# A change to a kernel

A Trainium2 kernel in Tile for eight cores. Each change is traced through the code before it is run; then its result is given, and at the end why.

## The inputs

From the reference program:

~~~python
kernel_name = 'mk_seq_postln_d1_jaxref_r4_d4c86f'
_drawn_inputs = setup_float32
def setup_float32(seed: int=0):
    np.random.seed(seed)
    _w = jnp.asarray
    def _L0_attn_setup():
        import jax, jax.numpy as jnp
        import numpy as np
        B, T, D = (2, 512, 1024)
        H = 32
        HKV = 1
        HD = D // H
        key = jax.random.key(0)
        ks = jax.random.split(key, 9)
        s = lambda fan_in: 1.0 / np.sqrt(fan_in)
        return {'x': jax.random.normal(ks[0], (B, T, D), dtype=jnp.float32), 'wq_w': jax.random.normal(ks[1], (H * HD, D), dtype=jnp.float32) * s(D), 'wq_b': jax.random.normal(ks[2], (H * HD,), dtype=jnp.float32) * 0.02, 'wk_w': jax.random.normal(ks[3], (HKV * HD, D), dtype=jnp.float32) * s(D), 'wk_b': jax.random.normal(ks[4], (HKV * HD,), dtype=jnp.float32) * 0.02, 'wv_w': jax.random.normal(ks[5], (HKV * HD, D), dtype=jnp.float32) * s(D), 'wv_b': jax.random.normal(ks[6], (HKV * HD,), dtype=jnp.float32) * 0.02, 'wo_w': jax.random.normal(ks[7], (D, H * HD), dtype=jnp.float32) * s(H * HD), 'wo_b': jax.random.normal(ks[8], (D,), dtype=jnp.float32) * 0.02}
    _L0_attn_in = _L0_attn_setup()
    def _L0_ffn_setup():
        import jax, jax.numpy as jnp
        import numpy as np
        FP8_MAX = 448.0
        EPS = 1e-12
        key = jax.random.key(0)
        kx, kw = jax.random.split(key)
        x = jax.random.normal(kx, (8, 512, 1024), dtype=jnp.float32)
        weight = jax.random.normal(kw, (1024, 1024), dtype=jnp.float32) * 0.02
        return {'x': x, 'weight': weight}
    _L0_ffn_in = _L0_ffn_setup()
    _d = {'L0_attn_x': _L0_attn_in['x'], 'L0_attn_wq_w': _L0_attn_in['wq_w'], 'L0_attn_wq_b': _L0_attn_in['wq_b'], 'L0_attn_wk_w': _L0_attn_in['wk_w'], 'L0_attn_wk_b': _L0_attn_in['wk_b'], 'L0_attn_wv_w': _L0_attn_in['wv_w'], 'L0_attn_wv_b': _L0_attn_in['wv_b'], 'L0_attn_wo_w': _L0_attn_in['wo_w'], 'L0_attn_wo_b': _L0_attn_in['wo_b'], 'L0_ffn_weight': _L0_ffn_in['weight']}
    _x0 = _d['L0_attn_x']
    _d['L0_attn_x'] = jax.random.normal(jax.random.fold_in(jax.random.key(0), 1), (2, 2048, 1024), dtype=_x0.dtype)
    del _x0
    return _d
def setup_float32(seed=0):
    import zlib
    import numpy as np
    out = dict(_drawn_inputs(seed))
    spreads = {}
    factors = {'L0_attn_wq_b': 31.818, 'L0_attn_wk_b': 64.0, 'L0_attn_wo_b': 3.015}
    for name, (base, spread) in spreads.items():
        noise = np.random.default_rng([zlib.crc32(name.encode()), seed]).standard_normal(out[name].shape)
        drawn = base * np.exp(spread * noise) if base else spread * noise
        out[name] = jnp.asarray(drawn.astype(out[name].dtype))
    for name, factor in factors.items():
        out[name] = (out[name] * factor).astype(out[name].dtype)
    return out
def setup_inputs():
    return {k: jnp.asarray(v).astype(jnp.bfloat16) for k, v in setup_float32(0).items()}
~~~

## The kernel

This version passes the check below.

~~~python
from concourse import bass, mybir
from concourse.libnrt import PhysicalAddress, get_dma_mask_from_physical
from concourse.replica_groups import logical_to_physical_core_id
BF = mybir.dt.bfloat16
F32 = mybir.dt.float32
ACTF = mybir.ActivationFunctionType
ALU = mybir.AluOpType
ENG = mybir.EngineType
AX = mybir.AxisListType
D, H, HD, NT = 1024, 32, 32, 512
EPS = 1e-5
PE_NS = 1 / 1.95
TILES = [3, 1, 0, 2]
ALL8 = [list(range(8))]
def input_shard_spec():
    eight = ("core_a", "core_b", "hbm")
    return {"L0_attn_x": ("core_a", None, None),
            "L0_attn_wo_w": (None, eight)}
def kernel(tc, ins, outs):
    nc = tc.nc
    PSUM = bass.MemoryType.PSUM
    with tc.tile_pool(name="const", bufs=1) as cp, \
         tc.tile_pool(name="pt", bufs=5) as ptp, \
         tc.tile_pool(name="work", bufs=2) as wp, \
         tc.tile_pool(name="ps_s", bufs=2, space=PSUM) as ps_s, \
         tc.tile_pool(name="ps_a", bufs=1, space=PSUM) as ps_a, \
         tc.tile_pool(name="ps_m", bufs=1, space=PSUM) as ps_m, \
         tc.manual_schedule(engines={ENG.PE, ENG.Activation, ENG.DVE, ENG.Pool, ENG.SP}):
        body(tc, nc, ins, outs[0], cp, ptp, wp, ps_s, ps_a, ps_m)
def body(tc, nc, ins, out, cp, ptp, wp, ps_s, ps_a, ps_m):
    startup = tc.tile_pool(name="startup", bufs=1)
    sp = startup.__enter__()
    x = ins["L0_attn_x"]
    wq, bq = ins["L0_attn_wq_w"], ins["L0_attn_wq_b"]
    wk, bk = ins["L0_attn_wk_w"], ins["L0_attn_wk_b"]
    wv, bv = ins["L0_attn_wv_w"], ins["L0_attn_wv_b"]
    wo, bo = ins["L0_attn_wo_w"], ins["L0_attn_wo_b"]
    wf = ins["L0_ffn_weight"]
    def after(dma, dep, why):
        tc.add_manual_dep(dma.ins, dep.ins.name,
                          mybir.DependencyInfo(mybir.DependencyClass.Sync, mybir.DependencyReason.DATA), reason=why)
    pid_s = nc.sync.partition_id()
    c_s = nc.sync.snap(pid_s % 4)
    wkvn = sp.tile([64, D], BF, name="wkvn")
    nc.scalar.dma_start(out=wkvn[0:32, :], in_=wk[:, :])
    nc.scalar.dma_start(out=wkvn[32:64, :], in_=wv[:, :])
    xr = x[0].rearrange("(j c) d -> c j d", c=4)
    xnat = sp.tile([128, 4, D], BF, name="xnat")
    for a in range(4):
        nc.sync.dma_start(out=xnat[:, a, :],
                          in_=xr[bass.ds(c_s, 1), a * 128:(a + 1) * 128, :].rearrange("o j d -> (o j) d"))
    wqn = sp.tile([128, 3, D], BF, name="wqn")
    nc.sync.dma_start(out=wqn[:, 0:2, :], in_=wq[0:256, :].rearrange("(h p) d -> p h d", p=128))
    nc.sync.dma_start(out=wqn[:, 2, :], in_=wq[bass.ds(pid_s * 128, 128), :])
    bnat = sp.tile([32, 128], BF, name="bnat")
    ident = cp.tile([128, 128], BF, name="ident")
    ones = cp.tile([128, 512], BF, name="ones")
    nc.vector.memset(ones[:], 1.0)
    nc.vector.memset(ident[:], 1.0)
    nc.vector.memset(bnat[:], 0.0)
    row = lambda b: b[:].rearrange("(o p) -> o p", o=1)
    nc.scalar.dma_start(out=bnat[16:17, 0:32], in_=row(bk))
    nc.scalar.dma_start(out=bnat[16:17, 32:64], in_=row(bv))
    nc.scalar.dma_start(out=bnat[0:8, :], in_=bq[:].rearrange("(h p) -> h p", p=128))
    nc.scalar.dma_start(out=bnat[8:16, :], in_=bo[:].rearrange("(h p) -> h p", p=128))
    nc.scalar.preload_act_table_set("natural_log_exp_and_others")
    nc.gpsimd.affine_select(out=ident[:], in_=ident[:], pattern=[[-1, 128]], compare_op=ALU.is_equal,
                            fill=0.0, base=0, channel_multiplier=1)
    m4 = sp.tile([32, 4, 128], BF, name="m4")
    nc.vector.memset(m4[:], 1.0)
    nc.gpsimd.affine_select(out=m4[:].rearrange("j c (e i) -> j c e i", e=4),
                            in_=m4[:].rearrange("j c (e i) -> j c e i", e=4),
                            pattern=[[1, 4], [-1, 4], [-4, 32]], compare_op=ALU.is_ge,
                            fill=0.0, base=0, channel_multiplier=4)
    pd = [cp.tile([128, 4, 4, 4, 128], BF, name=f"pd{i}") for i in range(2)]
    def zero_pd(eng, i):
        for e in range(1, 4):
            eng.memset(pd[i][:, e, :, :, 0:32 * e], 0.0)
    zero_pd(nc.gpsimd, 0)
    pid_v = nc.vector.partition_id()
    c_v = nc.vector.snap(pid_v % 4)
    b_v = nc.vector.snap(pid_v // 4)
    msel = sp.tile([32, 128], BF, name="msel")
    nc.vector.tensor_copy(msel[:], m4[:, bass.ds(c_v, 1), :].rearrange("j o p -> j (o p)"))
    warm = ps_s.tile([128, 512], F32, name="warm", tag="s")
    def warmup(n):
        for i in range(n):
            nc.tensor.matmul(warm[:], ones[:, 0:128], ones[:], start=True, stop=True)
    warmup(8)
    wkvT = sp.tile([128, 8, 64], BF, name="wkvT")
    biasT = cp.tile([128, 32], F32, name="biasT")
    mask = cp.tile([128, 32], BF, name="mask")
    pt = ps_a.tile([128, 8, 64], BF, name="tpa", tag="a")
    for d in range(8):
        nc.tensor.transpose(pt[:, d, :], wkvn[:, d * 128:(d + 1) * 128], ident[0:64, 0:64])
    nc.vector.tensor_copy(wkvT[:], pt[:])
    warmup(4)
    xT = sp.tile([128, 8, NT], BF, name="xT")
    kvl = sp.tile([64, NT], BF, name="kvl")
    pkv = ps_m.tile([64, 512], F32, name="pkv", tag="m")
    tps = []
    def kv_mm(a):
        cs = slice(a * 128, (a + 1) * 128)
        for d in range(8):
            nc.tensor.matmul(pkv[:, cs], wkvT[:, d, :], xT[:, d, cs], start=(d == 0), stop=(d == 7))
    tp1 = ps_s.tile([128, 3, 8, 128], BF, name="tp", tag="s")
    tp2 = None
    for a in range(4):
        if a == 3:
            tp2 = ps_s.tile([128, 3, 8, 128], BF, name="tp2", tag="s")
        pt = tp1[:, a, :, :] if a < 3 else tp2[:, 0, :, :]
        for d in range(8):
            nc.tensor.transpose(pt[:, d, :], xnat[:, a, d * 128:(d + 1) * 128], ident[:])
        cs = slice(a * 128, (a + 1) * 128)
        nc.vector.tensor_copy(xT[:, 0:5, cs], pt[:, 0:5, :])
        nc.scalar.copy(xT[:, 5:8, cs], pt[:, 5:8, :])
        if a:
            kv_mm(a - 1)
        else:
            warmup(2)
        if a == 3:
            pt = ps_a.tile([128, 64], BF, name="tpb", tag="a")
            nc.tensor.transpose(pt[:, 0:32], bnat[:], ident[0:32, 0:32])
            nc.tensor.transpose(pt[:, 32:64], msel[:], ident[0:32, 0:32])
            nc.vector.tensor_copy(biasT[:], pt[:, 0:32])
            nc.vector.tensor_copy(mask[:], pt[:, 32:64])
    kv_mm(3)
    kv_evac = nc.vector.tensor_scalar(kvl[:], pkv[:], biasT[0:64, 16:17], None, op0=ALU.add)
    wqTl = sp.tile([128, 3, 8, 128], BF, name="wqTl")
    tq = [ps_a.tile([128, 8, 128], BF, name="tpq", tag="a")[:], tp2[:, 1, :, :], tp2[:, 2, :, :]]
    for k in (0, 2, 1):
        for d in range(8):
            nc.tensor.transpose(tq[k][:, d, :], wqn[:, k, d * 128:(d + 1) * 128], ident[:])
        (nc.scalar.copy if k == 1 else nc.vector.tensor_copy)(wqTl[:, k, :, :], tq[k])
    wqT = sp.tile([128, 8, 8, 128], BF, name="wqT")
    kva = sp.tile([64, 8, NT], BF, name="kva")
    with tc.collective(replica_groups=ALL8, shared_outs=[wqT[:], kva[:]], sems=2) as cc:
        s0, s1 = cc.sems
        i0 = cc.remote_dma_broadcast_einops(kva[:], kvl[:], remote_sem=s0, repeat="R p f -> S p R f")
        i1 = cc.remote_dma_broadcast_einops(wqT[:].rearrange("p r d h -> p r (d h)"),
                                            wqTl[:, 2, :, :].rearrange("p d h -> p (d h)"),
                                            remote_sem=s1, repeat="R p f -> S p R f")
        cc.wait_inc(s0, i0, acquire=[kva[:]])
        cc.wait_inc(s1, i1, acquire=[wqT[:]])
    qT = cp.tile([128, 8, NT], BF, name="qT")
    xbT = cp.tile([128, 8, NT], BF, name="xbT")
    kT = cp.tile([128, 16, 4, 32], BF, name="kT")
    vT = sp.tile([32, 16, 4, 32], BF, name="vT")
    vv = cp.tile([128, 16, 33], BF, name="vv")
    nc.vector.memset(vv[:, :, 32:33], 1.0)
    def pieces(mms, per, hold):
        out_, cur, cols, first = [], [], 0, True
        for i, (c, f) in enumerate(mms):
            cur.append(f)
            cols += c
            if cols >= per or i == len(mms) - 1:
                lastp = i == len(mms) - 1
                out_.append((cols * PE_NS, first, hold if lastp else 0, (lambda fs=cur: [f() for f in fs])))
                cur, cols, first = [], 0, False
        return out_
    def run(items):
        for it in items:
            it[3]()
    def q_items(h):
        st = {}
        def mm(d):
            if d == 0:
                pool, tag = (ps_a, "a") if h == 1 else (ps_m, "m")
                st["pq"] = pool.tile([128, 512], F32, name="pk", tag=tag)
            nc.tensor.matmul(st["pq"][:], wqTl[:, h, d, :] if h < 2 else wqT[:, h, d, :], xT[:, d, :], start=(d == 0), stop=(d == 7))
            if d == 7:
                nc.vector.tensor_scalar(qT[:, h, :], st["pq"][:], biasT[:, h:h + 1], None, op0=ALU.add)
        return pieces([(512, lambda d=d: mm(d)) for d in range(8)], 1024, 900)
    woT = cp.tile([128, 8, D], BF, name="woT")
    def wo_items():
        st = {}
        def tr(d):
            if d == 0:
                st["p"] = ps_m.tile([128, 8, 128], BF, name="tpo", tag="m")
            nc.tensor.transpose(st["p"][:, d, :], won[:, d, :], ident[:])
            if d == 7:
                woS = sp.tile([128, D], BF, name="woS")
                woC = sp.tile([128, D], BF, name="woC")
                sm = sp.tile([128, 2], F32, name="wsum")
                nc.vector.tensor_copy(woS[:], st["p"][:].rearrange("p d h -> p (d h)"))
                nc.vector.reduce_sum(sm[:, 0:1], woS[:], axis=AX.X)
                nc.vector.tensor_scalar(sm[:, 1:2], sm[:, 0:1], 1.0 / D, None, op0=ALU.mult)
                nc.vector.tensor_scalar(woC[:], woS[:], sm[:, 1:2], None, op0=ALU.subtract)
                with tc.collective(replica_groups=ALL8, shared_outs=[woT[:]], sems=1) as cc:
                    (recv,) = cc.sems
                    inc = cc.remote_dma_broadcast_einops(woT[:], woC[:], remote_sem=recv, repeat="R p f -> S p R f")
                    cc.wait_inc(recv, inc, acquire=[woT[:]])
        return pieces([(128, lambda d=d: tr(d)) for d in range(8)], 1024, 900)
    def xmean_pre(eng=None):
        for o in range(8):
            nc.gpsimd.tensor_scalar(xbT[:, o, :], xT[:, o, :], biasT[:, 8 + o:9 + o], None, op0=ALU.add)
        xs = sp.tile([128, NT], F32, name="xs")
        nc.gpsimd.tensor_tensor(xs[:], xbT[:, 0, :], xbT[:, 1, :], op=ALU.add)
        for o in range(2, 8):
            nc.gpsimd.tensor_tensor(xs[:], xs[:], xbT[:, o, :], op=ALU.add)
        xs16 = sp.tile([128, 2, NT], BF, name="xs16")
        nc.gpsimd.tensor_copy(xs16[:, 0, :], xs[:])
        nc.gpsimd.tensor_tensor(xs16[:, 1, :], xs[:], xs16[:, 0, :], op=ALU.subtract)
        return xs16
    def xmean_items():
        def f():
            p = ps_m.tile([128, 512], F32, name="pk", tag="m")
            for k in range(2):
                nc.tensor.matmul(p[:], ones[:, 0:128], xs16[:, k, :], start=(k == 0), stop=(k == 1))
            xm = sp.tile([128, NT], BF, name="xm")
            nc.vector.tensor_scalar(xm[:], p[:], 1.0 / D, None, op0=ALU.mult)
            for o in range(8):
                nc.gpsimd.tensor_tensor(xbT[:, o, :], xbT[:, o, :], xm[:], op=ALU.subtract)
        return [(525.0, True, 900, f)]
    delayed = []
    now = [0]
    def delay(n, f):
        delayed.append((now[0] + n, f))
    def post_items(t, A):
        qs = slice(t * 128, (t + 1) * 128)
        AT = wp.tile([128, 8, 128], BF, name="AT", tag="AT")
        hT = wp.tile([128, 8, 128], BF, name="hT", tag="hT")
        hs = wp.tile([128, 8, 128], BF, name="hs", tag="hs")
        u = wp.tile([128, D], F32, name="u", tag="u")
        bs = wp.tile([128, 2, 6], F32, name="bs", tag="bs")
        s = wp.tile([128, 8], F32, name="sm", tag="sm")
        st = {}
        def tr(h):
            if h == 0:
                st["p"] = ps_m.tile([128, 8, 128], BF, name="tpt", tag="m")
            nc.tensor.transpose(st["p"][:, h, :], A[:, h * 128:(h + 1) * 128], ident[:])
            if h == 7:
                nc.vector.tensor_copy(AT[:], st["p"][:])
        def wom(ob, k, h):
            o = ob * 4 + k
            if k == 0 and h == 0:
                st["p"] = ps_m.tile([128, 4, 128], F32, name="pk", tag="m")
            nc.tensor.matmul(st["p"][:, k, :], woT[:, h, o * 128:(o + 1) * 128], AT[:, h, :],
                             start=(h == 0), stop=(h == 7))
            if k == 3 and h == 7:
                os = slice(ob * 4, ob * 4 + 4)
                nc.vector.tensor_tensor(hT[:, os, :], st["p"][:], xbT[:, os, qs], op=ALU.add)
                nc.gpsimd.tensor_tensor(hs[:, os, :], hT[:, os, :], hT[:, os, :], op=ALU.mult)
        def half(n, i):
            if i == 0:
                st["p"] = ps_m.tile([128, 512], F32, name="pk", tag="m")
            p = st["p"]
            if i < 8:
                nc.tensor.matmul(p[:], hT[:, i, :], wfn[:, i, n * 512:(n + 1) * 512],
                                 start=(i == 0), stop=False, skip_group_check=True)
            else:
                d = i - 8
                nc.tensor.matmul(p[:, d * 128:(d + 1) * 128], hT[:, 4 * n + d, :], ident[:],
                                 start=False, stop=(d == 3), skip_group_check=True)
            if i == 11:
                us = u[:, n * 512:(n + 1) * 512]
                nc.vector.tensor_copy(us, p[:])
                nc.vector.bn_stats(bs[:, n, :], us)
        def stats():
            ps = ps_m.tile([128, 1], F32, name="pst", tag="m")
            for d in range(8):
                nc.tensor.matmul(ps[:], hs[:, d, :], ones[:, 0:1], start=(d == 0), stop=(d == 7))
            nc.vector.tensor_scalar(s[:, 0:1], ps[:], 1.0 / D, EPS, op0=ALU.mult, op1=ALU.add)
        def fin():
            mv = wp.tile([128, 2], F32, name="mv", tag="mv")
            nc.vector.bn_aggr(mv[:], bs[:])
            nc.vector.scalar_tensor_tensor(s[:, 1:2], s[:, 0:1], EPS, mv[:, 1:2], op0=ALU.mult, op1=ALU.add)
            def act():
                nc.scalar.activation(s[:, 2:3], s[:, 1:2], ACTF.Ln)
                nc.scalar.activation(s[:, 3:4], s[:, 2:3], ACTF.Exp, scale=-0.5)
                y = wp.tile([128, D], BF, name="y", tag="y")
                nc.vector.tensor_scalar(y[:], u[:], mv[:, 0:1], s[:, 3:4], op0=ALU.subtract, op1=ALU.mult)
                send(y, t * 128)
            delay(2, act)
        ffn = lambda n: pieces([(512 if i < 8 else 128, lambda i=i: half(n, i)) for i in range(12)], 1024, 1400)
        items = pieces([(128, lambda h=h: tr(h)) for h in range(8)], 1024, 900)
        for ob in range(2):
            items += pieces([(128, lambda k=k, h=h, ob=ob: wom(ob, k, h)) for k in range(4) for h in range(8)],
                            1024, 900)
        return items + ffn(0) + [(8 * 25.0, True, 400, stats)] + ffn(1) + [(0.0, False, 0, fin)]
    sender = {}
    def open_sends():
        late = sender["pool"] = tc.tile_pool(name="late", bufs=1)
        lp = late.__enter__()
        land = []
        for i, t in enumerate(TILES):
            if i < 2:
                land.append(nc.dram_tensor(f"land{i}", [8, 128, D], BF)[:].rearrange("r p d -> p r d"))
            else:
                land.append(lp.tile([128, 8, D], BF, name=f"ya{i}")[:])
        sender["land"] = land
        sender["cm"] = tc.collective(replica_groups=ALL8, shared_outs=land, sems=len(TILES))
        sender["cc"] = sender["cm"].__enter__()
        sender["n"] = 0
    def close_sends():
        sender["cm"].__exit__(None, None, None)
        sender["pool"].__exit__(None, None, None)
    def send(y, j0):
        if not sender:
            startup.__exit__(None, None, None)
            open_sends()
        cc, i = sender["cc"], sender["n"]
        sender["n"] += 1
        ya, recv = sender["land"][i], cc.sems[i]
        for arm in tc.SwitchCoreId([ENG.Pool]):
            rank = arm.logical % 8
            phys = [logical_to_physical_core_id(arm.logical - rank + r, arm.node_id_4, trn_type="TRN2")
                    for r in range(8)]
            masks = [get_dma_mask_from_physical(phys[r], phys[0]) for r in range(8)]
            if rank:
                to = PhysicalAddress.from_phys(phys[0], node_id=arm.node_id_4)
                cc.remote_dma(ya[:, rank, :], y[:], remote_sem=recv, pid=to.pnc, routing_id=to.rid,
                              dma_engine_mask=masks[rank])
            else:
                if i == 0:
                    cc.wait_entry_barrier(synchronizes=[ya])
                cc.wait_inc(recv, sum(bin(m).count("1") for m in masks[1:]), acquire=[ya])
        with tc.If(pid_s == 0):
            for b in range(2):
                o = out[b].rearrange("(j c) d -> j c d", c=4)[j0:j0 + 128, :, :]
                if b == 0:
                    nc.sync.dma_start(out=o[:, 0:1, :], in_=y[:].unsqueeze(1))
                nc.sync.dma_start(out=o[:, 1 - b:4, :], in_=ya[:, 3 * b + 1:4 * b + 4, :])
    def spread(dst, p0, n0, n1):
        src = kva[p0:p0 + 32, bass.ds(b_v * 4, 4), n0 * 32:n1 * 32].rearrange("p e (n i) -> p n e i", i=32)
        return nc.vector.tensor_copy(dst[:, n0:n1, :, :], src)
    spreads = [spread(kT[32 * g:32 * g + 32], 0, 0, 2) for g in range(4)]
    first_spread = spreads[0]
    run(q_items(0))
    run(q_items(1))
    for g in range(4):
        spread(kT[32 * g:32 * g + 32], 0, 2, 16)
    spread(vT[:], 32, 0, 16)
    wfn = cp.tile([128, 8, D], BF, name="wfn")
    won = sp.tile([128, 8, 128], BF, name="won")
    dma = nc.sync.dma_start(out=won[:], in_=wo[:, :].rearrange("(k p) c -> p k c", p=128))
    after(dma, first_spread, "let the exchanges go first")
    for i in range(4):
        nc.sync.dma_start(out=wfn[:, 2 * i:2 * i + 2, :],
                          in_=wf[256 * i:256 * (i + 1), :].rearrange("(k p) n -> p k n", p=128))
    zero_pd(nc.gpsimd, 1)
    xs16 = xmean_pre()
    units = []
    avgroups = []
    def full_units(t, o):
        ids = []
        for m in range(2 * t):
            ids.append([])
            for g in range(4):
                ids[-1].append(len(units))
                units.append(dict(kind=("f",), g=g, w=512, hg=2 * o + 1,
                                  mm=[(2 * m + k, 2 * o, 2, t * 128, 128, k * 256) for k in range(2)]))
        return ids
    pdn = [0]
    def diag_units(t, pr):
        buf = pdn[0] % 2
        pdn[0] += 1
        ids = {}
        for e, parts in ((0, ((0, 0),)), (1, ((1, 0),)), (2, ((2, 0), (3, 256)))):
            for g in range(4):
                for ee, _ in parts:
                    ids.setdefault(ee, []).append(len(units))
                units.append(dict(kind=("d", e, buf, pr, t), g=g, w=[512, 384, 384][e], hg=4 * pr + 3,
                                  parts=parts,
                                  mm=[(4 * t + ee, 4 * pr, 4, t * 128 + 32 * ee, 128 - 32 * ee, off)
                                      for ee, off in parts]))
        return buf, ids
    for t in TILES:
        for pr in range(2):
            o = 2 * pr
            f0 = full_units(t, o)
            buf, dg = diag_units(t, pr)
            f1 = full_units(t, o + 1)
            for oo, fu in ((o, f0), (o + 1, f1)):
                seq = []
                df = [("d", e, buf, dg[e]) for e in range(4)]
                ff = [("f", m, fu[m]) for m in range(2 * t)]
                seq = ff + df if oo == o else df + ff
                for i, q in enumerate(seq):
                    avgroups.append(dict(t=t, o=oo, q=q, first=i == 0, last=i == len(seq) - 1,
                                         need=max(q[-1])))
    triples = [list(range(i, min(i + 3, len(units)))) for i in range(0, len(units), 3)]
    def emit_s(tr):
        s = ps_s.tile([128, 3, 512], F32, name="s", tag="s")
        for k in range(2):
            for si, ui in enumerate(tr):
                U = units[ui]
                if k < len(U["mm"]):
                    kb, h0, nh, q0, w, off = U["mm"][k]
                    g = U["g"]
                    nc.tensor.matmul(s[:, si, off:off + nh * w], kT[32 * g:32 * g + 32, kb, :, :].rearrange("p c i -> p (c i)"),
                                     qT[32 * g:32 * g + 32, h0:h0 + nh, q0:q0 + w], start=True, stop=True)
        return s
    SC = float(HD) ** -0.5
    masks = []
    def emit_exp(tr, s):
        p = None
        ns = 0.0
        i = 0
        while i < len(tr):
            U = units[tr[i]]
            j = i
            while j < len(tr) and units[tr[j]]["kind"] == U["kind"]:
                j += 1
            if U["kind"][0] == "f":
                if p is None:
                    p = ptp.tile([128, 3, 512], BF, name="p", tag="p")
                nc.scalar.activation(p[:, i:j, :], s[:, i:j, :], ACTF.Exp, scale=SC)
                for a in range(i, j):
                    units[tr[a]]["loc"] = (p, a)
                ns += (j - i) * 512 / 1.2 + 51
            else:
                buf = U["kind"][2]
                g0 = U["g"]
                for ee, off in U["parts"]:
                    w = 128 - 32 * ee
                    dst = pd[buf][:, ee, g0:g0 + j - i, :, :]
                    nc.scalar.activation(dst[:, :, :, 32 * ee:128],
                                         s[:, i:j, off:off + 4 * w].rearrange("p n (h q) -> p n h q", h=4),
                                         ACTF.Exp, scale=SC)
                    dm = dst[:, :, :, 32 * ee:32 * ee + 32].rearrange("p n h q -> p (n h) q")
                    masks.append((dm, 4 * (j - i)))
                    ns += (j - i) * 4 * w / 1.2 + 51
            i = j
        return ns
    avt = {}
    At = {}
    def emit_av(G):
        t, o = G["t"], G["o"]
        if G["first"]:
            avt[0] = ps_a.tile([128, 8, 33], F32, name="av", tag="a")
            if o == 0:
                At[t] = wp.tile([128, D], BF, name="A", tag="A")
        a = avt[0]
        q = G["q"]
        lst = []
        if q[0] == "f":
            for k in range(2):
                for g in range(4):
                    p, sl = units[q[2][g]]["loc"]
                    for hl in range(2):
                        lst.append((hl * 4 + g, 2 * q[1] + k, p[:, sl, (k * 2 + hl) * 128:(k * 2 + hl) * 128 + 128]))
        else:
            e, buf = q[1], q[2]
            for g in range(4):
                for hl in range(2):
                    lst.append((hl * 4 + g, 4 * t + e, pd[buf][:, e, g, (o % 2) * 2 + hl, :]))
        for i, (h, kb, lhs) in enumerate(lst):
            nc.tensor.matmul(a[:, h, :], lhs, vv[:, kb, :], start=G["first"] and i == 0, stop=G["last"],
                             skip_group_check=True)
        if G["last"]:
            rc = wp.tile([128, 8], F32, name="rc", tag="rc")
            nc.vector.reciprocal(rc[:], a[:, :, 32])
            nc.vector.tensor_tensor(At[t][:, o * 256:(o + 1) * 256].rearrange("p (h e) -> p h e", e=32), a[:, :, 0:32],
                                    rc[:].unsqueeze(2).to_broadcast([128, 8, 32]), op=ALU.mult)
            if o == 3:
                fill.extend(post_items(t, At[t]))
        return len(lst) * 25.0
    fill = []
    qdone = [1]
    def qmark(h):
        def f():
            qdone[0] = h
        return (0.0, False, 0, f)
    for h in range(2, 8):
        fill.extend(q_items(h) + [qmark(h)])
        if h == 3:
            fill.extend(wo_items())
    fill.extend(xmean_items())
    clk = dict(pe=0.0, dve=0.0, misc=0.0, av=0.0)
    def on_dve(ready, cost):
        clk["dve"] = max(clk["dve"], ready) + cost
        return clk["dve"]
    def do_fill(it):
        c, need, hold, f = it
        if need:
            clk["pe"] = max(clk["pe"], clk["misc"])
        f()
        clk["pe"] += c
        if hold:
            clk["misc"] = on_dve(clk["pe"] + 250, hold) + 100
    def need_q(tr):
        h = max(units[u]["hg"] for u in tr)
        while qdone[0] < h:
            do_fill(fill.pop(0))
    N = len(triples)
    stiles = {0: emit_s(triples[0]), 1: emit_s(triples[1])}
    pv = ps_m.tile([128, 16, 32], BF, name="pv", tag="m")
    for n in range(16):
        nc.tensor.transpose(pv[:, n, :], vT[:, n, :, :].rearrange("p c i -> p (c i)"), ident[0:32, 0:32])
    nc.vector.tensor_copy(vv[:, :, 0:32], pv[:])
    act_end = 500.0
    sready = {0: 0.0, 1: 400.0}
    clk["pe"] = 1800.0
    avq = list(avgroups)
    tof = {}
    pready = {}
    def av_start(G):
        if any(u not in pready for u in G["q"][-1]):
            return None
        r = max(pready[u] for u in G["q"][-1])
        return max(r, clk["av"]) if G["first"] else r
    def do_av():
        G = avq.pop(0)
        clk["pe"] = max(clk["pe"], av_start(G))
        clk["pe"] += emit_av(G)
        if G["last"]:
            clk["av"] = on_dve(clk["pe"] + 250, 500) + 100
    for t in range(N):
        now[0] = t
        tr = triples[t]
        for u in tr:
            tof[u] = t
        while avq and min(avq[0]["q"][-1]) <= (triples[t - 4][-1] if t >= 4 else -1) and avq[0]["q"][0] == "f":
            do_av()
        act_end = max(act_end, sready[t] + 230) + emit_exp(tr, stiles.pop(t))
        for f in [f for k, f in delayed if k <= t]:
            f()
        delayed[:] = [(k, f) for k, f in delayed if k > t]
        limit = act_end + 400
        while True:
            G = avq[0] if avq else None
            st = av_start(G) if G else None
            late = st is not None and min(G["q"][-1]) <= (triples[t - 2][-1] if t >= 2 else -1)
            can_av = st is not None and st <= clk["pe"] + 60 and clk["pe"] + 400 <= limit
            can_fill = bool(fill) and not (fill[0][1] and clk["misc"] > clk["pe"] + 60) and clk["pe"] + fill[0][0] <= limit
            if can_av and (late or not can_fill):
                do_av()
            elif can_fill:
                do_fill(fill.pop(0))
            else:
                nxt = [v for v in (st, clk["misc"] if fill else None) if v is not None and clk["pe"] < v < act_end - 300]
                if not nxt:
                    break
                clk["pe"] = min(nxt)
        done = act_end + 200
        for dm, n in masks:
            nc.vector.tensor_tensor(dm, dm, mask[:].unsqueeze(1).to_broadcast([128, n, 32]), op=ALU.mult)
            done = on_dve(act_end + 150, 70 + n * 17) + 100
        masks.clear()
        for u in tr:
            pready[u] = done
        if t + 2 < N:
            need_q(triples[t + 2])
            clk["pe"] = max(clk["pe"], act_end + 150) + 108
            stiles[t + 2] = emit_s(triples[t + 2])
            clk["pe"] += 263
            sready[t + 2] = clk["pe"]
            clk["pe"] += 108
    while avq:
        emit_av(avq.pop(0))
    while fill or delayed:
        if fill:
            fill.pop(0)[3]()
        now[0] += 1
        for f in [f for k, f in delayed if k <= now[0]]:
            f()
        delayed[:] = [(k, f) for k, f in delayed if k > now[0]]
    close_sends()
~~~

## The check

Each version is built for the chip and then run in the instruction-level simulator with its race detector on. The run must end, and the outputs must be finite and agree with the reference within bounds. A version can fail by a data race, a semaphore race, a deadlock, NaN or inf, wrong values, a read of memory that it has not written, or a refusal by the build. The simulator fills memory that was never written with NaN and refuses most reads of bytes that still belong to an earlier tile. Tile gives a tile its slot at its first write; tiles of one tag take their slots in the order in which the code first writes them, while other ready work may be reordered; a deadlock over slots is found when the kernel is built.

## Change 1, to the kernel above

~~~diff
--- before.py
+++ after.py
@@ -117,7 +117,7 @@
         if a:
             kv_mm(a - 1)
         else:
-            warmup(2)
+            warmup(4)
         if a == 3:
             pt = ps_a.tile([128, 64], BF, name="tpb", tag="a")
             nc.tensor.transpose(pt[:, 0:32], bnat[:], ident[0:32, 0:32])
@@ -161,22 +161,41 @@
     def run(items):
         for it in items:
             it[3]()
-    def q_items(h):
+    tail = [None]
+    def mtile(shape, dtype, name):
+        if tail[0] is None:
+            return ps_m.tile(shape, dtype, name=name, tag="m")
+        tail[0] += 1
+        return (ps_m, ps_s, ps_s)[tail[0] % 3].tile(shape, dtype, name=name, tag="mss"[tail[0] % 3])
+    def wq_l(h, d):
+        return wqTl[:, h, d, :] if h < 2 else wqT[:, h, d, :]
+    def qa_items(h0, nh, alt=False):
         st = {}
+        cs = slice(TILES[0] * 128, TILES[0] * 128 + 128)
+        def mm(k, d):
+            if k == 0 and d == 0:
+                st["pq"] = ps_a.tile([128, nh, 128], F32, name="pq", tag="a") if alt else mtile([128, nh, 128], F32, "pq")
+            nc.tensor.matmul(st["pq"][:, k, :], wq_l(h0 + k, d), xT[:, d, cs], start=(d == 0), stop=(d == 7))
+            if k == nh - 1 and d == 7:
+                nc.vector.tensor_tensor(qT[:, h0:h0 + nh, cs], st["pq"][:],
+                                        biasT[:, h0:h0 + nh].unsqueeze(2).to_broadcast([128, nh, 128]), op=ALU.add)
+        return pieces([(128, lambda k=k, d=d: mm(k, d)) for k in range(nh) for d in range(8)], 1024, 600)
+    def qb_items(h):
+        st = {}
+        lo, hi = (0, 384) if TILES[0] == 3 else (128, 512)
         def mm(d):
             if d == 0:
-                pool, tag = (ps_a, "a") if h == 1 else (ps_m, "m")
-                st["pq"] = pool.tile([128, 512], F32, name="pk", tag=tag)
-            nc.tensor.matmul(st["pq"][:], wqTl[:, h, d, :] if h < 2 else wqT[:, h, d, :], xT[:, d, :], start=(d == 0), stop=(d == 7))
+                st["pq"] = mtile([128, 384], F32, "pq")
+            nc.tensor.matmul(st["pq"][:], wq_l(h, d), xT[:, d, lo:hi], start=(d == 0), stop=(d == 7))
             if d == 7:
-                nc.vector.tensor_scalar(qT[:, h, :], st["pq"][:], biasT[:, h:h + 1], None, op0=ALU.add)
-        return pieces([(512, lambda d=d: mm(d)) for d in range(8)], 1024, 900)
+                nc.vector.tensor_scalar(qT[:, h, lo:hi], st["pq"][:], biasT[:, h:h + 1], None, op0=ALU.add)
+        return pieces([(384, lambda d=d: mm(d)) for d in range(8)], 768, 600)
     woT = cp.tile([128, 8, D], BF, name="woT")
     def wo_items():
         st = {}
         def tr(d):
             if d == 0:
-                st["p"] = ps_m.tile([128, 8, 128], BF, name="tpo", tag="m")
+                st["p"] = mtile([128, 8, 128], BF, "tpo")
             nc.tensor.transpose(st["p"][:, d, :], won[:, d, :], ident[:])
             if d == 7:
                 woS = sp.tile([128, D], BF, name="woS")
@@ -204,7 +223,7 @@
         return xs16
     def xmean_items():
         def f():
-            p = ps_m.tile([128, 512], F32, name="pk", tag="m")
+            p = mtile([128, 512], F32, "pk")
             for k in range(2):
                 nc.tensor.matmul(p[:], ones[:, 0:128], xs16[:, k, :], start=(k == 0), stop=(k == 1))
             xm = sp.tile([128, NT], BF, name="xm")
@@ -217,34 +236,52 @@
     def delay(n, f):
         delayed.append((now[0] + n, f))
     def post_items(t, A):
+        last = t == TILES[-1]
         qs = slice(t * 128, (t + 1) * 128)
-        AT = wp.tile([128, 8, 128], BF, name="AT", tag="AT")
-        hT = wp.tile([128, 8, 128], BF, name="hT", tag="hT")
-        hs = wp.tile([128, 8, 128], BF, name="hs", tag="hs")
-        u = wp.tile([128, D], F32, name="u", tag="u")
-        bs = wp.tile([128, 2, 6], F32, name="bs", tag="bs")
-        s = wp.tile([128, 8], F32, name="sm", tag="sm")
         st = {}
+        hsplit = 6 if last else 8
         def tr(h):
             if h == 0:
-                st["p"] = ps_m.tile([128, 8, 128], BF, name="tpt", tag="m")
-            nc.tensor.transpose(st["p"][:, h, :], A[:, h * 128:(h + 1) * 128], ident[:])
-            if h == 7:
-                nc.vector.tensor_copy(AT[:], st["p"][:])
-        def wom(ob, k, h):
+                st["AT"] = wp.tile([128, 8, 128], BF, name="AT", tag="AT")
+            if h in (0, hsplit):
+                st["h0"] = h
+                st["p"] = mtile([128, 8, 128], BF, "tpt")
+            nc.tensor.transpose(st["p"][:, h - st["h0"], :], A[:, h * 128:(h + 1) * 128], ident[:])
+            if h in (hsplit - 1, 7):
+                nc.vector.tensor_copy(st["AT"][:, st["h0"]:h + 1, :], st["p"][:, 0:h + 1 - st["h0"], :])
+        def wom(ob, k, h, h0, h1):
             o = ob * 4 + k
-            if k == 0 and h == 0:
-                st["p"] = ps_m.tile([128, 4, 128], F32, name="pk", tag="m")
-            nc.tensor.matmul(st["p"][:, k, :], woT[:, h, o * 128:(o + 1) * 128], AT[:, h, :],
-                             start=(h == 0), stop=(h == 7))
-            if k == 3 and h == 7:
+            if k == 0 and h == h0:
+                st["p"] = mtile([128, 4, 128], F32, "pk")
+                if ob == 0 and h1 == 8:
+                    st["hT"] = wp.tile([128, 8, 128], BF, name="hT", tag="hT")
+                    st["hs"] = wp.tile([128, 8, 128], BF, name="hs", tag="hs")
+            nc.tensor.matmul(st["p"][:, k, :], woT[:, h, o * 128:(o + 1) * 128], st["AT"][:, h, :],
+                             start=(h == h0), stop=(h == h1 - 1))
+            if k == 3 and h == h1 - 1:
                 os = slice(ob * 4, ob * 4 + 4)
-                nc.vector.tensor_tensor(hT[:, os, :], st["p"][:], xbT[:, os, qs], op=ALU.add)
-                nc.gpsimd.tensor_tensor(hs[:, os, :], hT[:, os, :], hT[:, os, :], op=ALU.mult)
+                if h1 < 8:
+                    if ob == 0:
+                        st["hP"] = cp.tile([128, 8, 128], F32, name="hP")
+                    nc.vector.tensor_tensor(st["hP"][:, os, :], st["p"][:], xbT[:, os, qs], op=ALU.add)
+                    return
+                hT, hs = st["hT"], st["hs"]
+                nc.vector.tensor_tensor(hT[:, os, :], st["p"][:], st["hP"][:, os, :] if last else xbT[:, os, qs],
+                                        op=ALU.add)
+                if last:
+                    nc.scalar.activation(hs[:, os, :], hT[:, os, :], ACTF.Square)
+                else:
+                    nc.gpsimd.tensor_tensor(hs[:, os, :], hT[:, os, :], hT[:, os, :], op=ALU.mult)
         def half(n, i):
+            hT = st["hT"]
             if i == 0:
-                st["p"] = ps_m.tile([128, 512], F32, name="pk", tag="m")
-            p = st["p"]
+                st["p%d" % n] = mtile([128, 512], F32, "pk")
+                if n == 0:
+                    if not last:
+                        st["u"] = wp.tile([128, D], F32, name="u", tag="u")
+                    st["bs"] = wp.tile([128, 2, 6], F32, name="bs", tag="bs")
+                    st["s"] = wp.tile([128, 8], F32, name="sm", tag="sm")
+            p = st["p%d" % n]
             if i < 8:
                 nc.tensor.matmul(p[:], hT[:, i, :], wfn[:, i, n * 512:(n + 1) * 512],
                                  start=(i == 0), stop=False, skip_group_check=True)
@@ -253,31 +290,47 @@
                 nc.tensor.matmul(p[:, d * 128:(d + 1) * 128], hT[:, 4 * n + d, :], ident[:],
                                  start=False, stop=(d == 3), skip_group_check=True)
             if i == 11:
-                us = u[:, n * 512:(n + 1) * 512]
-                nc.vector.tensor_copy(us, p[:])
-                nc.vector.bn_stats(bs[:, n, :], us)
+                if last:
+                    nc.vector.bn_stats(st["bs"][:, n, :], p[:])
+                else:
+                    us = st["u"][:, n * 512:(n + 1) * 512]
+                    nc.vector.tensor_copy(us, p[:])
+                    nc.vector.bn_stats(st["bs"][:, n, :], us)
         def stats():
-            ps = ps_m.tile([128, 1], F32, name="pst", tag="m")
+            ps = mtile([128, 1], F32, "pst")
             for d in range(8):
-                nc.tensor.matmul(ps[:], hs[:, d, :], ones[:, 0:1], start=(d == 0), stop=(d == 7))
-            nc.vector.tensor_scalar(s[:, 0:1], ps[:], 1.0 / D, EPS, op0=ALU.mult, op1=ALU.add)
+                nc.tensor.matmul(ps[:], st["hs"][:, d, :], ones[:, 0:1], start=(d == 0), stop=(d == 7))
+            nc.vector.tensor_scalar(st["s"][:, 0:1], ps[:], 1.0 / D, EPS, op0=ALU.mult, op1=ALU.add)
         def fin():
+            s = st["s"]
             mv = wp.tile([128, 2], F32, name="mv", tag="mv")
-            nc.vector.bn_aggr(mv[:], bs[:])
+            nc.vector.bn_aggr(mv[:], st["bs"][:])
             nc.vector.scalar_tensor_tensor(s[:, 1:2], s[:, 0:1], EPS, mv[:, 1:2], op0=ALU.mult, op1=ALU.add)
             def act():
                 nc.scalar.activation(s[:, 2:3], s[:, 1:2], ACTF.Ln)
                 nc.scalar.activation(s[:, 3:4], s[:, 2:3], ACTF.Exp, scale=-0.5)
                 y = wp.tile([128, D], BF, name="y", tag="y")
-                nc.vector.tensor_scalar(y[:], u[:], mv[:, 0:1], s[:, 3:4], op0=ALU.subtract, op1=ALU.mult)
-                send(y, t * 128)
-            delay(2, act)
-        ffn = lambda n: pieces([(512 if i < 8 else 128, lambda i=i: half(n, i)) for i in range(12)], 1024, 1400)
-        items = pieces([(128, lambda h=h: tr(h)) for h in range(8)], 1024, 900)
-        for ob in range(2):
-            items += pieces([(128, lambda k=k, h=h, ob=ob: wom(ob, k, h)) for k in range(4) for h in range(8)],
-                            1024, 900)
-        return items + ffn(0) + [(8 * 25.0, True, 400, stats)] + ffn(1) + [(0.0, False, 0, fin)]
+                if last:
+                    nc.vector.scalar_tensor_tensor(s[:, 4:5], mv[:, 0:1], -1.0, s[:, 3:4], op0=ALU.mult, op1=ALU.mult)
+                    nc.vector.tensor_scalar(y[:, 0:512], st["p0"][:], mv[:, 0:1], s[:, 3:4],
+                                            op0=ALU.subtract, op1=ALU.mult)
+                    nc.scalar.activation(y[:, 512:1024], st["p1"][:], ACTF.Identity, bias=s[:, 4:5], scale=s[:, 3:4])
+                    send(y, t * 128, 2)
+                else:
+                    nc.vector.tensor_scalar(y[:], st["u"][:], mv[:, 0:1], s[:, 3:4], op0=ALU.subtract, op1=ALU.mult)
+                    send(y, t * 128, 1)
+            delay(0 if last else 2, act)
+        trs = lambda h0, h1: pieces([(128, lambda h=h: tr(h)) for h in range(h0, h1)], 1024, 600)
+        wos = lambda ob, h0, h1: pieces([(128, lambda k=k, h=h: wom(ob, k, h, h0, h1)) for k in range(4)
+                                         for h in range(h0, h1)], 1024, 700)
+        ffn = lambda n: pieces([(512 if i < 8 else 128, lambda i=i: half(n, i)) for i in range(12)], 1024, 1300)
+        if last:
+            early = trs(0, 6) + wos(0, 0, 6) + wos(1, 0, 6)
+            order = [(0, 0, 4), (1, 0, 4), (0, 4, 12), (1, 4, 12)]
+            ff = [(0.0, False, 0, lambda n=n, a=a, b=b: [half(n, i) for i in range(a, b)]) for n, a, b in order]
+            return early, trs(6, 8) + wos(0, 6, 8) + wos(1, 6, 8) + ff + [(0.0, False, 0, stats), (0.0, False, 0, fin)]
+        return [], (trs(0, 8) + wos(0, 0, 8) + wos(1, 0, 8) + ffn(0) + [(8 * 25.0, True, 400, stats)] + ffn(1)
+                    + [(0.0, False, 0, fin)])
     sender = {}
     def open_sends():
         late = sender["pool"] = tc.tile_pool(name="late", bufs=1)
@@ -289,19 +342,23 @@
             else:
                 land.append(lp.tile([128, 8, D], BF, name=f"ya{i}")[:])
         sender["land"] = land
-        sender["cm"] = tc.collective(replica_groups=ALL8, shared_outs=land, sems=len(TILES))
+        sender["cm"] = tc.collective(replica_groups=ALL8, shared_outs=land, sems=len(TILES) + 1)
         sender["cc"] = sender["cm"].__enter__()
         sender["n"] = 0
+        sender["sem"] = 0
     def close_sends():
         sender["cm"].__exit__(None, None, None)
         sender["pool"].__exit__(None, None, None)
-    def send(y, j0):
+    def send(y, j0, parts):
         if not sender:
             startup.__exit__(None, None, None)
             open_sends()
         cc, i = sender["cc"], sender["n"]
         sender["n"] += 1
-        ya, recv = sender["land"][i], cc.sems[i]
+        w = D // parts
+        land = [(sender["land"][i][:, :, k * w:(k + 1) * w], y[:, k * w:(k + 1) * w]) for k in range(parts)]
+        sems = [cc.sems[sender["sem"] + k] for k in range(parts)]
+        sender["sem"] += parts
         for arm in tc.SwitchCoreId([ENG.Pool]):
             rank = arm.logical % 8
             phys = [logical_to_physical_core_id(arm.logical - rank + r, arm.node_id_4, trn_type="TRN2")
@@ -309,25 +366,27 @@
             masks = [get_dma_mask_from_physical(phys[r], phys[0]) for r in range(8)]
             if rank:
                 to = PhysicalAddress.from_phys(phys[0], node_id=arm.node_id_4)
-                cc.remote_dma(ya[:, rank, :], y[:], remote_sem=recv, pid=to.pnc, routing_id=to.rid,
-                              dma_engine_mask=masks[rank])
+                for (ya, yy), recv in zip(land, sems):
+                    cc.remote_dma(ya[:, rank, :], yy, remote_sem=recv, pid=to.pnc, routing_id=to.rid,
+                                  dma_engine_mask=masks[rank])
             else:
                 if i == 0:
-                    cc.wait_entry_barrier(synchronizes=[ya])
-                cc.wait_inc(recv, sum(bin(m).count("1") for m in masks[1:]), acquire=[ya])
+                    cc.wait_entry_barrier(synchronizes=[land[0][0]])
+                for (ya, _), recv in zip(land, sems):
+                    cc.wait_inc(recv, sum(bin(m).count("1") for m in masks[1:]), acquire=[ya])
         with tc.If(pid_s == 0):
-            for b in range(2):
-                o = out[b].rearrange("(j c) d -> j c d", c=4)[j0:j0 + 128, :, :]
-                if b == 0:
-                    nc.sync.dma_start(out=o[:, 0:1, :], in_=y[:].unsqueeze(1))
-                nc.sync.dma_start(out=o[:, 1 - b:4, :], in_=ya[:, 3 * b + 1:4 * b + 4, :])
+            o = [out[b].rearrange("(j c) d -> j c d", c=4)[j0:j0 + 128, :, :] for b in range(2)]
+            for k, (ya, yy) in enumerate(land):
+                nc.sync.dma_start(out=o[0][:, 0:1, k * w:(k + 1) * w], in_=yy.unsqueeze(1))
+            for k, (ya, yy) in enumerate(land):
+                nc.sync.dma_start(out=o[0][:, 1:4, k * w:(k + 1) * w], in_=ya[:, 1:4, :])
+                nc.sync.dma_start(out=o[1][:, :, k * w:(k + 1) * w], in_=ya[:, 4:8, :])
     def spread(dst, p0, n0, n1):
         src = kva[p0:p0 + 32, bass.ds(b_v * 4, 4), n0 * 32:n1 * 32].rearrange("p e (n i) -> p n e i", i=32)
         return nc.vector.tensor_copy(dst[:, n0:n1, :, :], src)
     spreads = [spread(kT[32 * g:32 * g + 32], 0, 0, 2) for g in range(4)]
     first_spread = spreads[0]
-    run(q_items(0))
-    run(q_items(1))
+    run(qa_items(0, 2))
     for g in range(4):
         spread(kT[32 * g:32 * g + 32], 0, 2, 16)
     spread(vT[:], 32, 0, 16)
@@ -348,7 +407,7 @@
             ids.append([])
             for g in range(4):
                 ids[-1].append(len(units))
-                units.append(dict(kind=("f",), g=g, w=512, hg=2 * o + 1,
+                units.append(dict(kind=("f",), t=t, g=g, w=512, hg=2 * o + 1,
                                   mm=[(2 * m + k, 2 * o, 2, t * 128, 128, k * 256) for k in range(2)]))
         return ids
     pdn = [0]
@@ -360,7 +419,7 @@
             for g in range(4):
                 for ee, _ in parts:
                     ids.setdefault(ee, []).append(len(units))
-                units.append(dict(kind=("d", e, buf, pr, t), g=g, w=[512, 384, 384][e], hg=4 * pr + 3,
+                units.append(dict(kind=("d", e, buf, pr, t), t=t, g=g, w=[512, 384, 384][e], hg=4 * pr + 3,
                                   parts=parts,
                                   mm=[(4 * t + ee, 4 * pr, 4, t * 128 + 32 * ee, 128 - 32 * ee, off)
                                       for ee, off in parts]))
@@ -425,6 +484,7 @@
         return ns
     avt = {}
     At = {}
+    posts = {}
     def emit_av(G):
         t, o = G["t"], G["o"]
         if G["first"]:
@@ -453,20 +513,24 @@
             nc.vector.reciprocal(rc[:], a[:, :, 32])
             nc.vector.tensor_tensor(At[t][:, o * 256:(o + 1) * 256].rearrange("p (h e) -> p h e", e=32), a[:, :, 0:32],
                                     rc[:].unsqueeze(2).to_broadcast([128, 8, 32]), op=ALU.mult)
+            if o == 2:
+                posts[t] = post_items(t, At[t])
+                fill.extend(posts[t][0])
             if o == 3:
-                fill.extend(post_items(t, At[t]))
+                fill.extend(posts[t][1])
         return len(lst) * 25.0
     fill = []
-    qdone = [1]
-    def qmark(h):
+    qdone = {TILES[0]: 1}
+    def qmark(t, h):
         def f():
-            qdone[0] = h
+            qdone[t] = h
         return (0.0, False, 0, f)
-    for h in range(2, 8):
-        fill.extend(q_items(h) + [qmark(h)])
-        if h == 3:
-            fill.extend(wo_items())
-    fill.extend(xmean_items())
+    fill.extend(qa_items(2, 2) + [qmark(TILES[0], 3)] + qa_items(4, 4) + [qmark(TILES[0], 7)])
+    fill.extend(wo_items())
+    for h in range(8):
+        fill.extend(qb_items(h) + [qmark(-1, h)])
+        if h == 2:
+            fill.extend(xmean_items())
     clk = dict(pe=0.0, dve=0.0, misc=0.0, av=0.0)
     def on_dve(ready, cost):
         clk["dve"] = max(clk["dve"], ready) + cost
@@ -480,9 +544,10 @@
         if hold:
             clk["misc"] = on_dve(clk["pe"] + 250, hold) + 100
     def need_q(tr):
-        h = max(units[u]["hg"] for u in tr)
-        while qdone[0] < h:
-            do_fill(fill.pop(0))
+        for u in tr:
+            t, h = units[u]["t"], units[u]["hg"]
+            while qdone.get(t if t == TILES[0] else -1, -1) < h:
+                do_fill(fill.pop(0))
     N = len(triples)
     stiles = {0: emit_s(triples[0]), 1: emit_s(triples[1])}
     pv = ps_m.tile([128, 16, 32], BF, name="pv", tag="m")
@@ -511,8 +576,9 @@
         tr = triples[t]
         for u in tr:
             tof[u] = t
-        while avq and min(avq[0]["q"][-1]) <= (triples[t - 4][-1] if t >= 4 else -1) and avq[0]["q"][0] == "f":
-            do_av()
+        if any(units[u]["kind"][0] == "f" for u in tr):
+            while len({tof[u] for G in avq if G["q"][0] == "f" for u in G["q"][-1] if u in tof and tof[u] != t}) >= 5:
+                do_av()
         act_end = max(act_end, sready[t] + 230) + emit_exp(tr, stiles.pop(t))
         for f in [f for k, f in delayed if k <= t]:
             f()
@@ -549,6 +615,7 @@
             clk["pe"] += 108
     while avq:
         emit_av(avq.pop(0))
+    tail[0] = 0
     while fill or delayed:
         if fill:
             fill.pop(0)[3]()
~~~

### Trace

1. Hunks in order.
 - `warmup(2)` becomes `warmup(4)`: the `warm` tile, tag "s".
 - `mtile` rotates tags m, s, s once `tail[0]` is set. `q_items` splits into `qa_items` (q columns of `TILES[0]`) and `qb_items` (the other 384).
 - `wo_items` and `xmean_items` draw from `mtile`.
 - `post_items` allocates lazily. Its last tile gets `hP`, a six/two head split, Square on ScalarE, and two live PSUM halves.
 - `open_sends`/`send`: one more semaphore, and two column parts for the last tile.
 - Units carry `t`. `qdone` becomes a dict. `posts` is filled at `o == 2`, and `fill` takes its lists at `o == 2` and `o == 3`. The fill order changes.
 - The forced-AV guard before `emit_exp` changes. `tail[0] = 0` follows the last AV.

2. Warmup. `warm` and `tp1` hold the two "s" slots. `tp2` is first written at a == 3, after the extra matmuls at a == 0, so it takes `warm`'s slot. Closed.

3. q columns. `TILES[0]` is 3, so `cs` is 384:512 and `lo, hi` is 0:384; together they cover 512. `qa_items(0,2)`, `(2,2)` and `(4,4)` cover all eight head blocks, and `qb_items` runs for h 0 to 7. The largest qa tile is 4*128*4 = 2048 B, one bank. Each k group starts only after the previous group finished, so a `start` that clears bits in the bank harms no open group. The evacuation adds PSUM to an SBUF broadcast on VectorE, with one PSUM tensor input: legal.

4. Does any score matmul read q before it is written? Triples 0 and 1 use tile 3 with h0=0, nh=2, written by `run(qa_items(0, 2))`. Diagonals with pr=0 have hg=3 and wait in `need_q` for `qmark(3,3)`. The second pair needs 5 or 7, both met by the mark at 7. Other tiles look up key -1, which starts at -1, so even hg=1 pops qb items first. Fill is FIFO with the q items ahead of every post, so it cannot run dry there. The same order puts `wo_items` and `xmean_items` before any post.

5. Startup pool. qb reads `xT`, `wqT` and `wqTl`. The first `send` exits `startup`, and it follows `fin` of tile 3, queued behind all qb items. Closed.

6. The `p` pool has five slots. The guard runs `while len({...tof[u] != t}) >= 5: do_av()` before a triple with full units. At t=0 the set is empty. After popping, at most four other triples are live, so the new tile is the fifth. Could `do_av` meet an unready front, making `max(clk["pe"], None)`? With five live full triples below t, a front full group of four units lies in the oldest two or three of them, and all triples below t have `pready`. If the front is diagonal, the live full units are `f1`, numbered after `dg`, so those diagonals are exponentiated and masked already. Closed.

7. Could a `pd` buffer be overwritten by an exp emitted before the AV that reads it? A diagonal is 12 units, four triples. The tightest reuse is tile 1 pr 1 to tile 0 pr 1: 8 full plus 12 diagonal units, over six triples. No explicit line forces it; the clock model does. A full triple gives ACT about 1331 ns; PE spends 479 on scores and about 300 on AV. `late` puts AV at least two triples old ahead of fill. Diagonal AV costs 8*200 = 1600 ns over about 4.4 us of ACT. Lag stays near two to four triples by this estimate. Early fill totals about 16.5 us against 40 triples of tile 3, so no burst of forced q items reaches tile 0. It closes on the estimate, not on a guard.

8. `A` has two slots: `At[2]` needs tile 1's transposes emitted first. About 17 triples pass between tile 1's post being queued and `At[2]`'s first write. Post work is about 9.6 us per tile, gated by holds of 600 to 1300 ns. That fits. `AT`, `hT` and `u` now appear only when used.

9. Last tile, early part. At `o == 2` columns 0:768 of `At` are written; `trs(0, 6)` reads exactly h 0 to 5. `hP` takes six heads plus `xbT` for both `ob`. The later `wom(ob,...,6,8)` adds two heads to `hP`, and `hT` is created at h == h0 with h1 == 8, before `half` reads it.

10. Last tile, tail. The final AV group needs the last triple's `pready`, so it is emitted after the loop and `posts[t][1]` runs with `tail` set. `p0`, `p1` and `pst` are three consecutive `mtile` calls, hence one m and two s slots; none waits for another. The score tiles were all consumed by exps. `p0` and `p1` sit in different banks, so interleaved accumulation is safe. `bn_stats` takes 512 fp32 from PSUM; ScalarE reads `p1` with [128,1] bias and scale. `-mean*rstd` as bias gives the same normalisation. Identity is a filler function; the Trainium skill says a load is placed before any activation needing one, which covers Square.

11. Sends. Semaphores: 1+1+1+2 = 5 = `len(TILES) + 1`. Each half has its own semaphore and expects the popcount of the masks, so no wait can be met by the other half. Output slices cover 0:1, 1:4 and 0:4 over both column halves. Delay 0 cannot overtake tile 0's send: more than two items lie between. The partial `acquire` slices name the bytes each wait covers.

12. Space grows by `hP`, 4096 B. Const: 256+1024+32768+128+64+8192+8192+4096+1056+16384+16384+4096 = 92640. `pt` 15360. Work 2*14496 = 28992. Startup: 74272, with `late` (32768) replacing it. Total 211264 B. The Trainium skill gives about 208 KiB usable, leaving about 1,600 B. PSUM stays 6+1+1 banks. Tight, yet it fits.

13. No fault follows from the lines. The riskiest new access is the pair `p0`/`p1` held together in the tail, closed by the m, s, s rotation; next come the SBUF margin and step 7's timing. The forecast is that this version passes.

Verdict before the run: it passes the check (chance of passing: 77 in 100).

### Result

The version passed the check.

## Why change 1 passed

A near version deadlocked:

~~~text
concourse.bass_interp.DeadlockException: Deadlock detected!
Tile p_2243 (needed by I-2244, InstActivation from kernel.py::467) is waiting for a slot of tag 'p' (without tag= or offset=, a tile's tag is its name) of pool 'pt' (bufs=5); all of that tag's slots are held by p_2111, p_2134, p_2170, p_2190, p_2226.
Tile s_2272 (needed by I-2273, InstMatmult from kernel.py::450) is waiting for a slot of tag 's' (without tag= or offset=, a tile's tag is its name) of pool 'ps_s' (bufs=2); all of that tag's slots are held by s_2219, s_2239.
If the tiles on a line above must be live at the same time, raise bufs= for their tag or give some of them another tag.
[cut]
~~~

From that version to this one:

~~~diff
--- before.py
+++ after.py
@@ -577,6 +577,7 @@
         for u in tr:
             tof[u] = t
-        while avq and min(avq[0]["q"][-1]) <= (triples[t - 4][-1] if t >= 4 else -1) and avq[0]["q"][0] == "f":
-            do_av()
+        if any(units[u]["kind"][0] == "f" for u in tr):
+            while len({tof[u] for G in avq if G["q"][0] == "f" for u in G["q"][-1] if u in tof and tof[u] != t}) >= 5:
+                do_av()
         act_end = max(act_end, sready[t] + 230) + emit_exp(tr, stiles.pop(t))
         for f in [f for k, f in delayed if k <= t]:
~~~

The easiest place to break is tag `p`, with five slots. Under `tc.manual_schedule`, PE and ACT keep emission order. An exp that needs a sixth tile waits for AV matmuls. If those are emitted after later score matmuls that need an `s` slot, nothing moves.

The near version shows it. `p_2243` finds all five slots held. `s_2272` finds both `s` slots held. By emission order these are the score tiles of the blocked exp's own triple and of the next one, so the blocked exp must read one of them.

Its guard required `avq[0]["q"][0] == "f"`. The age test alone would leave live full units only in triples t-3 to t-1, so a full group at the front cannot explain five held slots. The front was therefore a diagonal group, deduced since the message does not name it, and full tiles pile up behind.

The passing guard counts distinct earlier triples with unread full units and calls `do_av()` for either kind until at most four remain. The new tile is the fifth. A popped group is ready: its units lie no later than the second oldest of the live full triples, and all units of earlier triples have `pready`.

The starting kernel had the old guard and passed; there the clock-driven loop likely emitted diagonal AV in time. The rule comes from the code, the slot holding from the message.

On a chip. No chip run of this version is shown, and a pass in the simulator leaves that open.

The trace in hindsight. The forecast was right. Step 6 decided it: at most four other live triples, and a front group of either kind that is ready.

False in step 6: "the oldest two or three of them"; four consecutive units in triples of three always span exactly two. False in step 7: "about 4.4 us of ACT"; 4267 ns plus eight activations at 51 is about 4.7 us. Also in step 7, "about 16.5 us"; 31744 columns at 1/1.95 plus 525 is about 16.8 us.

Too narrow in step 6: "the live full units are `f1`"; tile 0 has no full units, so behind its diagonals they are tile 2's `f0`. Those are also numbered after `dg`, and the conclusion holds. False in step 8: "holds of 600 to 1300 ns"; the `stats` item of a post has a hold of 400.

Step 7 rested its `pd` reuse on a timing estimate; the pass settles it for this schedule. The pass also settles the space margin of about 1,600 B and the `p0`/`p1` tail.

To carry over. When a guard bounds how many pool slots await readers in a fixed emission order, check that it drains whatever stands at the front of the queue: a test on the front's kind lets tiles pile up behind it.
